# A change to a kernel

A Trainium2 kernel in raw Bass. Each change is traced through the code before it is run; then its result is given, and at the end why.

## The inputs

From the reference program:

~~~python
kernel_name = 'mk_decoder_postln_d2_seqx_r4_aec3b8'
~~~

The reference program's inputs, by name, type and shape:

~~~text
x: float32 [32, 128, 256]
ctx_1024: float32 [32, 128, 256]
mask_BxS2_bk0: bool [32, 128]
L0_attn_a_param: float32 [256]
L0_attn_w_in: float32 [8, 32, 32]
L0_attn_b_in: float32 [8, 32]
L0_attn_w_a: float32 [8, 32, 32]
L0_attn_b_a: float32 [8, 32]
L0_xattn_Wq: float32 [256, 256]
L0_xattn_Wk: float32 [256, 256]
L0_xattn_Wv: float32 [256, 256]
L0_ffn_wg: float32 [256, 8]
L0_ffn_w1: float32 [8, 256, 1024]
L0_ffn_b1: float32 [8, 1024]
L0_ffn_w2: float32 [8, 1024, 256]
L0_ffn_b2: float32 [8, 256]
L1_attn_wq: float32 [256, 2, 128]
L1_attn_wk: float32 [256, 2, 128]
L1_attn_wv: float32 [256, 2, 128]
L1_attn_wo: float32 [2, 128, 256]
L1_xattn_Wq: float32 [256, 256]
L1_xattn_bq: float32 [256]
L1_xattn_Wk: float32 [256, 256]
L1_xattn_bk: float32 [256]
L1_xattn_Wv: float32 [256, 256]
L1_xattn_bv: float32 [256]
L1_xattn_Wo: float32 [256, 256]
L1_xattn_bo: float32 [256]
L1_ffn_hasher_w: float32 [32, 256]
L1_ffn_keys: float32 [64, 32]
L1_ffn_values_down: float32 [64, 256, 32]
L1_ffn_values_up: float32 [64, 32, 256]
L1_ffn_scale: float32 [1]
~~~

## The kernel

This version passes the check below. Parts that the changes do not touch are left out, as marked.

~~~python
from contextlib import ExitStack
import numpy as np
import concourse.bass as bass
from concourse import mybir
F32 = mybir.dt.float32
BF16 = mybir.dt.bfloat16
F32R = mybir.dt.float32r
I32 = mybir.dt.int32
U8 = mybir.dt.uint8
ALU = mybir.AluOpType
ACT = mybir.ActivationFunctionType
AX = mybir.AxisListType.X
P = 128
B, S, D = 32, 128, 256
NC_ = D // P
UB = 2
T = UB * S
# ... lines 18 to 22 left out
SLOTS = E0 * CAP
# ... lines 24 to 79 left out
class Arena:
    def __init__(self, nc, start, tile, size):
        self.nc, self.start, self.tile, self.size, self.at = nc, start, tile, size, 0
    def reset(self, at=0):
        self.at = at
    def take(self, shape, rounded=None):
        n = int(np.prod(shape[1:]))
        if rounded:
            self.at = -(-self.at // 8) * 8
        assert self.at + n <= self.size, (self.at + n, self.size)
        self.at += n
        if rounded:
            return self.view(rounded, self.at - n, shape)
        return self.shaped(self.tile[:, self.at - n:self.at], shape)
    def view(self, name, at, shape):
        n = int(np.prod(shape[1:]))
        tile = self.nc.alloc_sbuf_tensor_at(name, [P, n], F32R, offset=self.start + 4 * at)
        return self.shaped(tile[:, :], shape)
    @staticmethod
    def shaped(ap, shape):
        if len(shape) > 2:
            names = "abcdef"[:len(shape) - 1]
            ap = ap.rearrange("p (" + " ".join(names) + ") -> p " + " ".join(names),
                              **dict(zip(names, shape[1:])))
        return ap
class Unit:
    def __init__(self, i, c, m=2):
        self.i, self.c, self.m = i, c, m
        self.fixed = isinstance(i, int)
    @property
    def n(self):
        return self.c if self.fixed else self.i * self.m + self.c
    def div(self, k):
        return self.c // k if self.fixed else self.i * (self.m // k) + self.c // k
    @property
    def p(self):
        return self.c % 2
    def back(self, k):
        return Unit(self.i, self.c - k, self.m)
    def at(self, k, count):
        u = self.back(k)
        return u if not u.fixed or 0 <= u.n < count else None
def pipelined(eng, count, lag, step, unroll=2, peel=0, first=0, tail=None):
    head = lag + 2
    head += (count - head) % unroll
    for t in range(first, head):
        step(Unit(0, t, unroll))
    with eng.Fori(0, (count - head - peel) // unroll) as i:
        for j in range(unroll):
            step(Unit(i, head + j, unroll))
    for t in range(count - peel, count + (lag if tail is None else tail)):
        step(Unit(0, t, unroll))
def done(eng, sem, u, per=1):
    if u.fixed and u.n < 0:
        return
    eng.wait_ge(sem, (u.n + 1) * per)
def landed(eng, sems, u, per=1):
    if u.fixed and u.n < 0:
        return
    eng.wait_ge(sems[u.p], (u.div(2) + 1) * (16 * per))
def landed4(eng, sems, u, per=1):
    if u.fixed and u.n < 0:
        return
    eng.wait_ge(sems[u.c % 4], (u.div(4) + 1) * (16 * per))
def decoder(nc, a, where, out):
    ctx = ExitStack()
    with ctx:
# ... lines 147 to 149 left out
        def sem(name):
            in_use.append(nc.alloc_semaphore(name))
            return in_use[-1]
        def sem2(name):
            return [sem(name + "_0"), sem(name + "_1")]
        psum = ctx.enter_context(nc.psum_tensor("psum", [P, 8, 512], F32))
        def bank(k):
            return psum[:, k, :]
# ... lines 158 to 160 left out
        cF_d = nc.dram_tensor("cF_d", [UNITS, P, NC_ * T], F32, kind="Internal").ap()
# ... lines 162 to 164 left out
        kv_d = nc.dram_tensor("kv_d", [UNITS, P, 2, NC_ * T], F32, kind="Internal").ap()
# ... lines 166 to 178 left out
        w = {n: arena_w.take([P, NC_, D]) for n in
             ("L0_xattn_Wq", "L0_xattn_Wk", "L0_xattn_Wv", "L1_attn_wq", "L1_attn_wk", "L1_attn_wv",
              "L1_attn_wo", "L1_xattn_Wk", "L1_xattn_Wv")}
# ... lines 182 to 199 left out
        arena_x = Arena(nc, -(-nc.sbuf_base // 32) * 32, sb("arena_x", [P, ARENA_X]), ARENA_X)
# ... lines 201 to 242 left out
        for name in ("L1_xattn_Wq", "L1_xattn_Wk", "L1_xattn_Wv", "L1_xattn_Wo"):
# ... lines 244 to 284 left out
        def setup_sync(sp):
            for dst, src in loads:
                sp.dma_start(dst, src).then_inc(s_const, 16)
            sp.wait_ge(s_zero, 1)
            for dst, src in diag:
                sp.dma_start(dst, src).then_inc(s_const, 16)
# ... lines 291 to 339 left out
        def ln_bn(dve, u, src, stats, sems):
            for b in range(UB):
                ins = nc.vector.bn_stats(stats[:, b, 0:6], src[:, b, :])
# ... lines 343 to 353 left out
        def ln_stats(dve, u, src, stats, sems):
            ln_bn(dve, u, src, stats, sems)
            ln_moments(dve, u, stats, sems)
            ln_eps(dve, u, stats, sems)
        def ln_apply(dve, u, src, dst, stats, sems):
            s_st, s_ag, s_rs, s_out = sems
            done(dve, s_rs, u)
            for b in range(UB):
                ins = nc.vector.tensor_scalar(dst[:, b, :], src[:, b, :], stats[:, b, 6:7], stats[:, b, 8:9],
# ... lines 363 to 368 left out
        def to_feature(dst, src):
            for c in range(NC_):
                for b in range(UB):
                    ins = nc.tensor.transpose(dst[:, c * T + b * S:c * T + (b + 1) * S],
                                              src[:, b, c * P:(c + 1) * P], ident)
            return ins
        def project_features(dst, name, src):
            for m in range(NC_):
                for c in range(NC_):
                    ins = nc.tensor.matmul(dst[:, m * T:(m + 1) * T], w[name][:, c, m * P:(m + 1) * P],
                                           src[:, c, :], start=(c == 0), stop=(c == NC_ - 1))
            return ins
        def project_rows(dst, name, src):
            for b in range(UB):
                for c in range(NC_):
                    ins = nc.tensor.matmul(dst[:, b * D:(b + 1) * D], src[:, c, b * S:(b + 1) * S],
                                           w[name][:, c, :], start=(c == 0), stop=(c == NC_ - 1))
            return ins
# ... lines 387 to 394 left out
        def low_part(dst, src, high):
            return nc.vector.tensor_tensor(dst, src, high.bitcast(F32), ALU.subtract)
# ... lines 397 to 415 left out
        arena_y.reset(12800)
# ... lines 417 to 420 left out
        a_in, a_inc, a_cst = sem2("a_in"), sem2("a_inc"), sem2("a_cst")
# ... lines 422 to 432 left out
        a_st = sem2("a_st")
        A_LAG = 6
        def a_sync(sp):
            def step(t):
                u0, u3, u4, u6 = (t.at(k, UNITS) for k in (0, 3, 4, 6))
                if u0:
                    done(sp, aT_x, u0.back(2))
                    sp.dma_start(A["x"][:, u0.p, :, :], x_u[u0.n]).then_inc(a_in[u0.p], 16)
                if u3:
                    done(sp, aT_c, u3.back(2))
                    sp.dma_start(A["cx"][:, u3.p, :, :], ctx_u[u3.n]).then_inc(a_inc[u3.p], 16)
                if u4:
                    done(sp, a_cF, u4)
                    sp.dma_start(cF_d[u4.n], A["cF"][:, u4.p].rearrange("p c t -> p (c t)")).then_inc(a_cst[u4.p], 16)
                if u6:
                    done(sp, a_x2, u6)
                    sp.dma_start(x2_u[u6.n], A["x2"][:, u6.p, :, :]).then_inc(a_st[u6.p], 16)
                if t.fixed and t.n == 2:
                    for dst, src in late:
                        sp.dma_start(dst, src).then_inc(s_late, 16)
                if t.fixed and t.n == UNITS:
                    m_weights(sp, Unit(0, 0))
                    m_weights(sp, Unit(0, 2))
                if t.fixed and t.n == UNITS + 1:
                    for k in range(2):
                        landed(sp, a_cst, Unit(0, 2 + k))
                    for k in range(4):
                        kv_load(sp, Unit(0, k, 4))
            pipelined(sp, UNITS, A_LAG, step)
        def a_tensor(pe):
            pe.wait_ge(s_vec, 1)
            pe.wait_ge(s_mask, 1)
            def project(dst, name, src, par=False):
                for m in range(NC_):
                    for c in range(NC_):
                        ws = w[name][:, c, m::2] if par else w[name][:, c, m * P:(m + 1) * P]
                        ins = nc.tensor.matmul(dst[:, m * T:(m + 1) * T], ws, src[:, c, :],
                                               start=(c == 0), stop=(c == NC_ - 1))
                return ins
            def step(t):
# ... lines 473 to 550 left out
                if t.fixed and t.n == UNITS + A_LAG - 2:
# ... lines 552 to 554 left out
                    kv_project(pe, Unit(0, 0, 4))
            pipelined(pe, UNITS, A_LAG, step)
        def a_scalar(act):
            act.wait_ge(s_setup, N_SETUP)
            act.wait_ge(a_init, 2)
            def step(t):
# ... lines 561 to 592 left out
                if u6:
                    done(act, aT_x2, u6)
                    done(act, a_logit, u6.back(2))
                    nc.scalar.activation(A["x2F"][:, u6.p], chunks(bank(0)), ACT.Copy).then_inc(a_x2F, 1)
                if u3:
                    done(act, aT_x1, u3)
                    done(act, a_q, u3.back(2))
                    nc.scalar.activation(A["x1F"][:, u3.p], chunks(bank(1)), ACT.Copy).then_inc(a_x1F, 1)
                if u6:
                    done(act, a_logit, u6)
                    nc.scalar.activation(logits[:, bass.ds(u6.n * UB, UB), :],
                                         bank(7)[:, 256:256 + UB * E0].rearrange("p (b e) -> p b e", e=E0),
                                         ACT.Copy).then_inc(a_lg, 1)
                if u4:
                    done(act, a_v, u4)
                    done(act, a_ret, u4.back(2))
                    nc.scalar.activation(A["v"][:, u4.p], seqs(bank(6)), ACT.Copy).then_inc(a_vs, 1)
                if u3:
# ... lines 611 to 613 left out
                    nc.scalar.activation(A["cF"][:, u3.p], chunks(bank(3)), ACT.Copy).then_inc(a_cF, 1)
                if u0:
                    done(act, aT_x, u0)
                    done(act, a_r1, u0.back(2))
                    nc.scalar.activation(A["xF"][:, u0.p], chunks(bank(2)), ACT.Copy).then_inc(a_xF, 1)
            pipelined(act, UNITS, A_LAG, step)
        def a_vector(dve):
            def bc(name, n):
                return table(name)[:, None, :].broadcast_to([P, n, S])
            def xpos(src, cos, sin, t1, t2, s_t):
                q = src.rearrange("p (c b s) -> p c b s", c=NC_, b=UB)
                nc.vector.tensor_tensor(t1.rearrange("p c (b s) -> p (c b) s", b=UB),
                                        src.rearrange("p (n s) -> p n s", s=S), bc(cos, NC_ * UB),
# ... lines 627 to 736 left out
        arena_x.reset()
        R["lane_oh"] = arena_x.take([P, KB, P])
        R["block_id"] = arena_x.take([P, KB, NB + 1])
        KV = {"kv": arena_x.take([P, 4, 2, NC_ * T])}
# ... lines 741 to 753 left out
        arena_y.reset(10240)
        KV["cF"] = arena_y.take([P, 4, NC_, T])
# ... lines 756 to 760 left out
        def r_vector(dve):
# ... lines 762 to 768 left out
            def first_max(src, m, oh):
                then(nc.vector.tensor_reduce(m, src, AX, ALU.max))
                then(nc.vector.tensor_tensor(R["eq"], src, over_e(m), ALU.is_equal))
# ... lines 772 to 822 left out
            for j in range(M_BEFORE):
                split_piece(dve, Unit(0, 0), 0, j)
# ... lines 825 to 832 left out
            pe.wait_ge(r_v, RV_ONEHOT)
            oh = R["oh"].rearrange("p c b e -> p (c b e)")
            nc.tensor.matmul(bank(0), table("before"), oh, start=True, stop=True)
            nc.tensor.matmul(bank(1), table("ones"), oh, start=True, stop=True).then_inc(r_rank, 1)
        def r_slot_rows(pe, part):
            pe.wait_ge(r_oh, 2 * (part + 1))
            n = KB // R_PARTS
            for k in range(part * n, (part + 1) * n):
                ins = nc.tensor.matmul(bank(6)[:, 0:NB + 1], R["lane_oh"][:, k, :], R["block_id"][:, k, :],
                                       start=(k == 0), stop=(k == KB - 1))
            if part == R_PARTS - 1:
# ... lines 844 to 850 stand in the diff
        def kv_project(pe, u):
            landed4(pe, kv_in, u)
            done(pe, kv_s, u.back(2), 2)
            project_features(bank(2 + 2 * u.p), "L1_xattn_Wk", KV["cF"][:, u.c % 4])
            project_rows(bank(3 + 2 * u.p), "L1_xattn_Wv", KV["cF"][:, u.c % 4]).then_inc(kv_p, 1)
        def kv_tensor(pe):
            for s, per in ((a_dec, 1), (a_vs, 1), (a_qr, 1), (a_qp, 2), (a_kt, 2), (a_r2, 1), (a_sc, 1),
                           (a_x1F, 1), (a_x2F, 1), (a_lg, 1)):
                pe.wait_ge(s, UNITS * per)
            for n in range(1, KV_FIRST):
                kv_project(pe, Unit(0, n, 4))
                if n == 1:
                    r_ranks(pe)
                if n == 5:
                    r_slot_rows(pe, 0)
                if n == 6:
# ... lines 867 to 872 stand in the diff
                done(act, kv_p, u)
                landed4(act, kv_st, u.back(4))
                nc.scalar.activation(KV["kv"][:, u.c % 4, 0], bank(2 + 2 * u.p), ACT.Copy).then_inc(kv_s, 1)
                nc.scalar.activation(KV["kv"][:, u.c % 4, 1], bank(3 + 2 * u.p), ACT.Copy).then_inc(kv_s, 1)
            for n in range(KV_FIRST):
                step(Unit(0, n, 4))
        def r_sync(sp):
            sp.wait_ge(s_setup, N_SETUP)
            for k in range(2):
                sp.wait_ge(a_cst[k], 16 * per_parity)
            sp.wait_ge(a_lg, UNITS)
            def step(t):
                u0, u2 = t.at(0, KV_FIRST), t.at(2, KV_FIRST)
                if u0 and u0.n >= 4:
                    kv_load(sp, u0)
                if u2:
                    done(sp, kv_s, u2, 2)
                    sp.dma_start(kv_d[u2.n], KV["kv"][:, u2.c % 4]).then_inc(kv_st[u2.c % 4], 16)
            for n in range(KV_FIRST + 2):
                step(Unit(0, n, 4))
# ... lines 893 to 897 left out
        MT = 512
        MS = MT // P
        TILES = SLOTS // MT
        HC = HID0 // P
        M = {}
        arena_y.reset()
        arena_x.reset()
        M["x"] = arena_x.take([P, 2, MS, D])
        M["y"] = arena_x.take([P, 2, MS, D])
        M["hr"] = arena_x.take([P, 4, MT])
        M["xF"] = arena_x.take([P, 2, 2, NC_, MT], "m_xF_parts")
        M["h"] = arena_x.take([P, 2, HC, MT], "m_h_parts")
        WN = NC_ * HID0
        M["w"] = arena_y.take([P, 2, 2, WN])
        M["w_high"] = arena_y.view("m_w_high", 0, [P, 2, 2, WN])
        M["w1_low"] = arena_y.take([P, 2, WN], "m_w1_low")
        M["w2_low"] = arena_x.take([P, 2, WN], "m_w2_low")
        M["piece"] = arena_y.take([P, WN // 4], "m_piece")
        b1_e = sb("b1_e", [P, 2, HC])
        m_w, m_b1 = sem2("m_w"), sem("m_b1")
# ... lines 918 to 924 stand in the diff
        PIECES, PW = 4, WN // 4
        def m_weights(sp, v):
            buf = (v.c // 2) % 2
            sp.dma_start(M["w"][:, buf, 0].rearrange("p (c h) -> p c h", c=NC_), w1_e[v.div(2)]).then_inc(m_w[buf], 16)
            sp.dma_start(M["w"][:, buf, 1].rearrange("p (c d) -> p c d", c=HC), w2_e[v.div(2)]).then_inc(m_w[buf], 16)
        def m_gpsimd(pool):
            for k in range(2):
                pool.wait_ge(a_st[k], 16 * per_parity)
            pool.wait_ge(r_rows, 1)
            for n in range(TILES):
                u = Unit(0, n)
                done(pool, m_T, u.back(2))
                for q in range(MS):
                    at = n * MS + q
                    nc.gpsimd.indirect_dma_start(
                        out=M["x"][:, u.p, q, :], out_offset=None, in_=x2_d.rearrange("b s d -> (b s) d"),
                        in_offset=bass.IndirectOffsetOnAxis(ap=slot_row[:, at:at + 1], axis=0),
                        ).then_inc(m_in[u.p], 16)
        def m_sync(sp):
            def step(t):
                v = t.back(-2)
                if t.c % 2 == 0 and not (t.fixed and not 2 <= t.n < TILES - 2):
                    done(sp, m_yp, t.back(1))
                    m_weights(sp, v)
                u = t.at(2, TILES)
# ... lines 950 to 955 stand in the diff
            def step(t):
                u = t.at(1, TILES)
                if t.fixed and t.n == 1:
                    for k in range(4):
                        pe.wait_ge(kv_st[k], 16 * ((KV_FIRST + 3 - k) // 4))
                if u:
                    wb = (u.c // 2) % 2
                    w1 = [x.rearrange("p (c h) -> p c h", c=NC_) for x in (M["w_high"][:, wb, 0], M["w1_low"][:, wb])]
                    w2 = [x.rearrange("p (c d) -> p c d", c=HC) for x in (M["w_high"][:, wb, 1], M["w2_low"][:, wb])]
                    pe.wait_ge(m_ws, (u.div(2) + 1) * 2 * PIECES)
                    done(pe, m_xF, u, 2)
                    for m in range(HC):
# ... lines 968 to 971 left out
                        for c in range(NC_):
                            ins = matmul_split(bank(2 + m % 4), [x[:, c, m * P:(m + 1) * P] for x in w1],
                                               [M["xF"][:, u.p, k, c, :] for k in range(2)], c == 0, c == NC_ - 1)
                        ins.then_inc(m_hp, 1)
                u0 = t.at(0, TILES)
                if u0:
                    landed(pe, m_in, u0, MS)
                    done(pe, m_xF, u0.back(1), 2)
                    for c in range(NC_):
                        for q in range(MS):
                            ins = nc.tensor.transpose(bank(c)[:, q * P:(q + 1) * P],
                                                      M["x"][:, u0.p, q, c * P:(c + 1) * P], ident)
                    ins.then_inc(m_T, 1)
                if u:
                    done(pe, m_y, u.back(1), 2)
                    for m in range(HC):
                        pe.wait_ge(m_hl, u.n * HC + (m + 1))
                        for q in range(MS):
                            ins = matmul_split(bank(6 + q // 2)[:, (q % 2) * D:(q % 2 + 1) * D],
                                               [M["h"][:, k, m, q * P:(q + 1) * P] for k in range(2)],
                                               [x[:, m, :] for x in w2], m == 0 and q % 2 == 0, m == HC - 1)
                    ins.then_inc(m_yp, 1)
            pipelined(pe, TILES, 1, step, unroll=4, peel=4)
        def m_scalar(act):
            def step(t):
                u = t.at(1, TILES)
                if u:
                    if u.c % 2 == 0:
                        act.wait_ge(m_b1, u.div(2) + 1)
                    for m in range(HC):
                        if m >= 4:
                            act.wait_ge(m_hl, u.n * HC + m - 3)
                        else:
                            done(act, m_hl, u.back(1), HC)
                        act.wait_ge(m_hp, u.n * HC + (m + 1))
                        nc.scalar.activation(M["hr"][:, m % 4, :], bank(2 + m % 4), ACT.Relu,
                                             bias=b1_e[:, (u.c // 2) % 2, m:m + 1]).then_inc(m_hs, 1)
                        if m == 0:
                            done(act, m_yp, u.back(1))
                        nc.scalar.activation(M["h"][:, 0, m, :], bank(2 + m % 4), ACT.Relu,
                                             bias=b1_e[:, (u.c // 2) % 2, m:m + 1]).then_inc(m_hh, 1)
                u0 = t.at(0, TILES)
                if u0:
                    done(act, m_T, u0)
                    done(act, m_hp, u0.back(2), HC)
                    for c in range(NC_):
                        nc.scalar.activation(M["xF"][:, u0.p, 0, c, :], bank(c), ACT.Copy).then_inc(m_xh, 1)
            pipelined(act, TILES, 1, step, unroll=4, peel=4)
        M_BEFORE = 4
        def split_piece(dve, v, which, k):
            buf, n = (v.c // 2) % 2, v.div(2) * (2 * PIECES) + (which * PIECES + k)
            at = slice(k * PW, (k + 1) * PW)
            low = (M["w1_low"], M["w2_low"])[which][:, buf, at]
            if not (v.fixed and n == 0):
                dve.wait_ge(m_ws, n)
            nc.vector.tensor_copy(M["piece"], M["w"][:, buf, which, at]).then_inc(m_wa, 1)
            dve.wait_ge(m_wa, n + 1)
            low_part(low, M["w"][:, buf, which, at], M["piece"]).then_inc(m_wb, 1)
            dve.wait_ge(m_wb, n + 1)
            nc.vector.tensor_copy(M["w_high"][:, buf, which, at], M["piece"].bitcast(F32)).then_inc(m_ws, 1)
        def m_vector(dve):
            def step(t):
                u = t.at(1, TILES)
                if u:
                    v = u.back(-2)
                    more = not (v.fixed and v.n >= TILES)
# ... lines 1038 to 1042 left out
                    for m in range(HC):
                        if m == 0:
                            done(dve, m_yp, u.back(1))
                        dve.wait_ge(m_hh, u.n * HC + (m + 1))
                        low_part(M["h"][:, 1, m, :], M["hr"][:, m % 4, :], M["h"][:, 0, m, :]).then_inc(m_hl, 1)
# ... lines 1048 to 1051 left out
                u0 = t.at(0, TILES)
                if u0:
                    done(dve, m_hp, u0.back(2), HC)
                    for c in range(NC_):
                        dve.wait_ge(m_xh, u0.n * NC_ + (c + 1))
                        low_part(M["xF"][:, u0.p, 1, c, :], bank(c), M["xF"][:, u0.p, 0, c, :]).then_inc(m_xF, 1)
                if u:
                    done(dve, m_yp, u)
                    landed(dve, m_st, u.back(2))
                    for k in range(2):
                        nc.vector.tensor_tensor(M["y"][:, u.p, 2 * k:2 * k + 2, :], seqs(bank(6 + k)),
                                                b2_b[:, bass.ds(u.div(2), 1), :].broadcast_to([P, 2, D]),
                                                ALU.add).then_inc(m_y, 1)
            for k in range(M_BEFORE, 2 * PIECES):
                split_piece(dve, Unit(0, 0), k // PIECES, k % PIECES)
            pipelined(dve, TILES, 1, step, unroll=4, peel=4)
        add("sync", m_sync)
        add("gpsimd", m_gpsimd)
        add("tensor", m_tensor)
        add("scalar", m_scalar)
        add("vector", m_vector)
# ... lines 1073 to 1078 stand in the diff
        C = {}
        for n in ("x2", "v", "x4"):
            C[n] = arena_y.take([P, 2, UB, D])
        C["x3"] = arena_y.take([P, 4, UB, D])
        C["y"] = arena_y.take([P, 2, TOP0, UB, D])
        C["x3F"] = arena_y.take([P, NC_, T])
        C["q"] = arena_y.take([P, 2, H1, T])
        C["k"] = arena_y.take([P, H1, T])
        C["t2q"] = arena_y.take([P, H1, T])
        C["t2k"] = arena_y.take([P, H1, T])
        C["e"] = arena_y.take([P, 2, UB * H1, S])
# ... lines 1090 to 1097 left out
        C_st3, C_st4 = sb("C_st3", [P, UB, 12]), sb("C_st4", [P, UB, 12])
        c_in, c_y, c_st = sem2("c_in"), sem2("c_y"), sem2("c_st")
        c_idx, c_mix, c_x3T, c_q, c_k, c_v, c_S, c_pT, c_o, c_wo = (
            sem("c_" + n) for n in ("idx", "mix", "x3T", "q", "k", "v", "S", "pT", "o", "wo"))
        c_x3F, c_q2, c_k2, c_vs, c_ex, c_pTs, c_os = (
            sem("c_" + n) for n in ("x3F", "q2", "k2", "vs", "ex", "pTs", "os"))
        c_qt, c_qr, c_kt, c_kr, c_mx, c_sub, c_sum, c_p = (
            sem("c_" + n) for n in ("qt", "qr", "kt", "kr", "mx", "sub", "sum", "p"))
        ln3 = [sem("ln3_" + n) for n in ("st", "ag", "rs", "out")]
        ln4 = [sem("ln4_" + n) for n in ("st", "ag", "rs", "out")]
        c_x3, c_x4 = ln3[3], ln4[3]
# ... lines 1109 to 1143 stand in the diff
                    sp.dma_start(C["x2"][:, u.p], x2_u[u.n]).then_inc(c_in[u.p], 16)
                u = t.at(5, UNITS)
                if u:
                    done(sp, c_x4, u)
                    sp.dma_start(x4_u[u.n], C["x4"][:, u.p]).then_inc(c_st[u.p], 16)
                if t.fixed and t.n == 0:
                    sp.dma_start(X["mask_u8"], a["mask"].rearrange("(a b) s -> a (b s)", a=1)
                                 .broadcast_to([P, B * S])).then_inc(x_mask_in, 16)
                if t.fixed and t.n == UNITS:
                    for k in range(4):
                        sp.wait_ge(kr_st[k], 16 * ((KV_REST + 3 - k) // 4))
                    for k in range(E_EARLY):
                        e_load(sp, Unit(0, k, 4))
# ... lines 1157 to 1169 left out
        def ln_result(act, u, src, dst, stats, sems):
            done(act, sems[2], u, 2)
            for b in range(UB):
                ins = nc.scalar.activation(dst[:, b, :], src[:, b, :], ACT.Identity, scale=stats[:, b, 8:9],
# ... lines 1174 to 1179 left out
            def step(t):
                u, u0, u1, u4 = t.at(0, UNITS), t.at(1, UNITS), t.at(2, UNITS), t.at(5, UNITS)
                if u4:
                    root_and_shift(pool, u4, C_st4, ln4)
                if u:
                    landed(pool, c_y, u.back(2), 4)
                    nc.gpsimd.tensor_copy(c_idx_t[:, u.p], slot_g[:, :, bass.ds(u.n * UB, UB)]).then_inc(c_idx, 1)
                    done(pool, c_idx, u)
                    carry(pool, 2)
                    done(pool, c_mix, u.back(2), 2)
                    carry(pool, 3)
                    for k in range(TOP0):
                        for b in range(UB):
                            nc.gpsimd.indirect_dma_start(
                                out=C["y"][:, u.p, k, b, :], out_offset=None, in_=y_d,
                                in_offset=bass.IndirectOffsetOnAxis(ap=c_idx_t[:, u.p, k, b:b + 1], axis=0),
                                ).then_inc(c_y[u.p], 16)
                if u0:
                    root_and_shift(pool, u0, C_st3, ln3)
                if u1:
                    rope_sum(u1, C["q"][:, u1.p], C["t2q"], c_qt, c_qr)
                    rope_sum(u1, C["k"], C["t2k"], c_kt, c_kr)
            pipelined(pool, UNITS, C_LAG, step, unroll=4)
# ... lines 1203 to 1209 stand in the diff
                for h in range(H1):
                    for c in range(NC_):
                        ins = nc.tensor.matmul(bank(k)[:, h * T:(h + 1) * T], w[name][:, c, h * P:(h + 1) * P],
# ... lines 1213 to 1218 stand in the diff
                    done(pe, c_x3F, u1.back(1))
                    to_feature(bank(0), C["x3"][:, u1.c % 4]).then_inc(c_x3T, 1)
                if u3:
                    done(pe, c_p, u3)
                    done(pe, c_pTs, u3.back(1))
                    for n in range(UB * H1):
                        ins = nc.tensor.transpose(bank(5)[:, n * S:(n + 1) * S], C["e"][:, u3.p, n, :], ident)
                    ins.then_inc(c_pT, 1)
                if u1:
                    done(pe, c_x3F, u1)
# ... lines 1229 to 1264 left out
                    ins.then_inc(c_v, 1)
                if u3:
                    done(pe, c_x4, u3.back(1))
                    done(pe, c_os, u3)
                    for b in range(UB):
                        nc.tensor.matmul(bank(7)[:, b * D:(b + 1) * D], ident, C["x3"][:, u3.c % 4, b, :],
                                         start=True, stop=False)
                        for h in range(H1):
                            ins = nc.tensor.matmul(bank(7)[:, b * D:(b + 1) * D], C["oF"][:, h, b * S:(b + 1) * S],
                                                   w["L1_attn_wo"][:, h, :], start=False, stop=(h == H1 - 1))
# ... lines 1275 to 1282 stand in the diff
                    done(act, c_v, u1.back(1))
                    nc.scalar.activation(C["x3F"], chunks(bank(0)), ACT.Copy).then_inc(c_x3F, 1)
                if u3:
                    done(act, c_pT, u3)
                    done(act, c_o, u3.back(1))
                    nc.scalar.activation(C["pT"], heads(bank(5)), ACT.Copy).then_inc(c_pTs, 1)
                if u4:
                    landed(act, c_st, u4.back(2))
                    ln_result(act, u4, seqs(bank(7)), C["x4"][:, u4.p], C_st4, ln4)
                if u1:
                    done(act, c_q, u1)
                    done(act, c_S, u1.back(2))
                    nc.scalar.activation(C["q"][64:P, u1.p], bank(1)[64:P, :].rearrange("p (h t) -> p h t", h=H1),
                                         ACT.Copy).then_inc(c_q2, 1)
# ... lines 1297 to 1305 left out
                if u3:
                    done(act, c_o, u3)
                    done(act, c_wo, u3.back(1))
                    nc.scalar.activation(C["oF"], chunks(bank(6)), ACT.Copy).then_inc(c_os, 1)
                if u1:
                    done(act, c_k, u1)
                    done(act, c_S, u1.back(1))
                    nc.scalar.activation(C["k"][64:P], bank(2)[64:P, :].rearrange("p (h t) -> p h t", h=H1),
                                         ACT.Copy).then_inc(c_k2, 1)
# ... lines 1315 to 1317 left out
                if u2:
                    done(act, c_sum, u2)
                    for n in range(UB * H1):
                        ins = nc.scalar.activation(C["e"][:, u2.p, n, :], C["e"][:, u2.p, n, :], ACT.Copy,
                                                   scale=C["rec"][:, n:n + 1])
                    ins.then_inc(c_p, 1)
                if u1:
                    done(act, c_v, u1)
                    done(act, c_o, u1.back(2))
                    nc.scalar.activation(C["v"][:, u1.p], seqs(bank(3)), ACT.Copy).then_inc(c_vs, 1)
            pipelined(act, UNITS, C_LAG, step, unroll=4)
        def c_vector(dve):
            def rope_products(src, dst, t2, s_t):
                s3 = heads(src)
# ... lines 1332 to 1387 left out
        arena_x.reset()
# ... lines 1389 to 1411 left out
        x_in, x_st = sem2("x_in"), sem2("x_st")
# ... lines 1413 to 1421 left out
        def seq_done(eng, s, u, b, per=1, k=None):
            if u.fixed and u.n < 0:
                return
            if b < 0:
                u, b = u.back(1), b + 2
                if u.fixed and u.n < 0:
# ... lines 1428 to 1430 left out
        def e_load(sp, u):
# ... lines 1432 to 1437 left out
            sp.dma_start(X["kv"][:, u.p], kv_d[u.n]).then_inc(x_in[u.p], 16)
# ... lines 1439 to 1441 left out
        def e_sync(sp):
            def step(t):
                u = t.at(0, UNITS)
                if u and not (u.fixed and u.n < E_EARLY):
                    e_load(sp, u)
                if t.fixed and t.n == 1:
                    for k in range(2):
                        sp.wait_ge(c_st[k], 16 * per_parity)
                    d_weights(sp)
                u = t.at(4, UNITS)
                if u:
                    e_store(sp, u)
                if t.fixed and t.n == UNITS - 1:
                    d_load(sp, Unit(0, 0, 4))
                    d_load(sp, Unit(0, 1, 4))
            pipelined(sp, UNITS, E_LAG, step, unroll=4, peel=4, tail=E_TAIL)
            e_store(sp, Unit(0, UNITS - 2, 4))
            for part, per in ((x_ks, 4), (x_vs, 1), (x_q, 1), (x_mask, 1), (x_xb, 1)):
                sp.wait_ge(part, UNITS * per)
            d_spread(sp, Unit(0, 0, 4), None)
        def e_gpsimd(pool):
            def step(t):
                u = t.at(3, UNITS)
                if u:
                    rstd(pool, u, X_st, ln5)
                u = t.at(0, UNITS)
                if u:
                    landed(pool, x_in, u, 2)
                    done(pool, x_r, u.back(4))
                    for b in range(UB):
                        ins = nc.gpsimd.tensor_tensor(X["xb"][:, u.c % 4, b, :], X["x4"][:, u.p, b, :], bo_b[:, :],
                                                      ALU.add)
                    ins.then_inc(x_xb, 1)
                    if t.fixed and t.n == 0:
                        pool.wait_ge(x_mask_in, 16)
                    seq_done(pool, x_S, u.back(2), 1)
                    done(pool, x_mkey, u.back(1))
                    carry(pool, 4)
                    nc.gpsimd.tensor_copy(X["mask"][:, u.p, :],
                                          X["mask_u8"][:, bass.ds(u.n * T, T)]).then_inc(x_mask, 1)
                    seq_done(pool, x_ex, u.back(2), 1, 2)
                    done(pool, x_mask, u)
                    carry(pool, 5)
                    nc.gpsimd.tensor_copy(X["mask_key"][:, u.p, :],
                                          mask_key[:, bass.ds(u.n * UB, UB)]).then_inc(x_mkey, 1)
            pipelined(pool, UNITS, E_LAG, step, unroll=4, peel=4, tail=E_TAIL)
        def e_output(pe, u):
            seq_done(pe, x_at, u, 1)
            project_rows(bank(6), "L1_xattn_Wo", X["aF"]).then_inc(x_wo, 1)
        D0, D1 = Unit(0, 0, 4), Unit(0, 1, 4)
        def e_tensor(pe):
# ... lines 1493 to 1544 left out
            def step(t):
                u0, u1, u2, u3 = (t.at(k, UNITS) for k in range(4))
                if t.fixed and t.n == 1:
# ... lines 1548 to 1596 left out
                if u0:
                    done(pe, x_xF, u0)
                    project_features(bank(6), "L1_xattn_Wq", X["x4F"]).then_inc(x_q, 1)
# ... lines 1600 to 1604 left out
        def e_scalar(act):
# ... lines 1606 to 1611 left out
            def less_rows(u, b):
                seq_done(act, x_mxT, u, b)
                seq_done(act, x_less, u.back(1), b, 2)
                nc.scalar.activation(X["mT"][:, b, :], bank(0)[:, 0:P], ACT.Copy).then_inc(x_mT, 1)
            def step(t):
# ... lines 1617 to 1634 left out
                if u0:
# ... lines 1636 to 1645 left out
                    nc.scalar.activation(X["x4F"], chunks(bank(6)), ACT.Copy).then_inc(x_xF, 1)
# ... lines 1647 to 1672 left out
        def e_vector(dve):
# ... lines 1674 to 1696 left out
            def step(t):
# ... lines 1698 to 1728 left out
                if t.fixed and 4 <= t.n < 8:
# ... lines 1730 to 1735 left out
                if t.fixed and UNITS - 4 <= t.n < UNITS:
# ... lines 1737 to 1750 left out
        arena_y.reset()
        arena_w.reset(N_KEEP)
# ... lines 1753 to 1774 left out
        arena_x.reset()
        K["w"] = arena_x.take([P, 2, WH, T])
        assert arena_x.at <= 4608
        arena_x.reset(4608)
# ... lines 1779 to 1782 left out
        d_in, d_st = sem2("d_in"), sem2("d_st")
        d_wst, d_wl = sem("d_wst"), sem2("d_wl")
# ... lines 1785 to 1829 left out
        def d_sync(sp):
            def step(t):
                u0, u1, u2, u3 = (t.at(k, UNITS) for k in range(4))
                if u0:
                    d_load(sp, u0)
                if t.fixed and t.n == 2:
                    e_store(sp, Unit(0, UNITS - 1, 4))
                if u3:
                    done(sp, d_out, u3)
                    sp.dma_start(out_u[u3.n], K["x5"][:, u3.c % 4]).then_inc(d_st[u3.p], 16)
                if u1:
                    d_spread(sp, u1, u2)
# ... lines 1842 to 1844 left out
        def d_gpsimd(pool):
            def step(t):
                u2, u3 = t.at(2, UNITS), t.at(3, UNITS)
                for s in range(SL):
                    if u2:
                        slice_done(pool, d_gh, u2, s)
                        slice_done(pool, d_up, u2, s - 4)
                        nc.gpsimd.tensor_tensor(K["gP"][:, s % 4, 1], K["g"][:, s % 2],
                                                K["gP"][:, s % 4, 0].bitcast(F32), ALU.subtract).then_inc(d_gl, 1)
                    if s == 1 and t.fixed and t.n == 2:
                        rstd(pool, Unit(0, UNITS - 1, 4), X_st, ln5)
                    if s == 3 and u3:
                        rstd(pool, u3, K_st, ln6)
# ... lines 1858 to 1862 left out
        def d_hash(pe, u, k):
            done(pe, d_xF, u)
            if u.fixed and u.n == 1:
# ... lines 1866 to 1880 left out
        def d_weights_turn(pe, u):
            done(pe, d_top, u, N_TOP)
            if u.fixed and u.n == 0:
# ... lines 1884 to 1886 left out
        def d_tensor(pe):
# ... lines 1888 to 1890 left out
            def up(u, s):
                slice_done(pe, d_gl, u, s)
                if u.fixed and u.n == 0 and s == 0:
                    pe.wait_ge(x_r, UNITS)
                if u.fixed and u.n == 1 and s == 0:
                    seq_done(pe, x_at, Unit(0, UNITS - 1), 1)
# ... lines 1897 to 1904 left out
            def step(t):
                u0, u1, u2, u3 = (t.at(k, UNITS) for k in range(4))
                for s in range(SL):
                    if u2:
# ... lines 1909 to 1911 left out
                        if u2.fixed and u2.n == 0 and s == 2:
                            seq_done(pe, x_ex, Unit(0, UNITS - 1), 1, 2)
# ... lines 1914 to 1927 left out
                    if s == 1 and t.fixed and t.n == 2:
                        e_output(pe, Unit(0, UNITS - 1, 4))
# ... lines 1930 to 1938 left out
        def d_take_turned(act, u, k):
# ... lines 1940 to 1942 left out
            nc.scalar.activation(K["x5F"][:, u.p], chunks(bank(k)), ACT.Copy).then_inc(d_xF, 1)
        def d_take_hash(act, u, k):
            done(act, d_h, u)
            done(act, d_sim, u.back(1))
            nc.scalar.activation(K["hF"], bank(k)[0:PD, 0:T], ACT.Copy).then_inc(d_hF, 1)
        def d_take_similar(act, u):
            done(act, d_sim, u)
            done(act, d_top, u.back(1), N_TOP)
            nc.scalar.activation(K["sim"], bank(1)[:, T:T + UB * NE1].rearrange("p (b e) -> p b e", b=UB),
                                 ACT.Copy).then_inc(d_sims, 1)
# ... lines 1953 to 1955 left out
        def d_high_x5(act, u):
            done(act, d_xF, u)
            slice_done(act, d_z, u.back(2), SL - 1)
            nc.scalar.activation(K["x5P"][:, u.p, 0], K["x5F"][:, u.p], ACT.Copy).then_inc(d_xh, 1)
        def d_take_weights(act, u):
            done(act, d_wTp, u)
            done(act, d_wst, u.back(1), 32)
            nc.scalar.activation(K["wT"], bank(1)[:, T + S:T + 2 * S], ACT.Copy).then_inc(d_wT, 1)
        def d_scalar(act):
            def high(u, s):
                slice_done(act, d_g, u, s)
                slice_done(act, d_up, u, s - 4)
                nc.scalar.activation(K["gP"][:, s % 4, 0], K["g"][:, s % 2], ACT.Copy).then_inc(d_gh, 1)
            def step(t):
                u0, u1, u2 = t.at(0, UNITS), t.at(1, UNITS), t.at(2, UNITS)
                for s in range(SL):
                    if u2:
                        slice_done(act, d_z, u2, s)
                        slice_done(act, d_t, u2, s - 2)
                        nc.scalar.activation(K["th"][:, s % 2], bank(2 + s % 4).rearrange("p (k t) -> p k t", k=2),
                                             ACT.Tanh,
                                             scale=0.5).then_inc(d_th, 1)
                        if s >= 1:
                            high(u2, s - 1)
                        if s == SL - 1:
                            high(u2, s)
                    if s == 1 and u1:
                        d_exp(act, u1)
                    if s == 3 and u1:
                        d_high_x5(act, u1)
                    if s == 5 and u1:
                        d_take_weights(act, u1)
                    if s == 5 and u0:
                        d_take_turned(act, u0, 0)
                    if s == 6 and u0:
                        d_take_hash(act, u0, 1)
                    if s == 7 and u0:
                        d_take_similar(act, u0)
            pipelined(act, UNITS, D_LAG, step, unroll=4, first=2)
        def choose(dve, u, part):
# ... lines 1996 to 2003 left out
            if part == 0:
                if u.fixed and u.n == 0:
# ... lines 2006 to 2047 left out
        def d_vector(dve):
            def step(t):
                u1, u2, u3 = t.at(1, UNITS), t.at(2, UNITS), t.at(3, UNITS)
                for s in range(SL):
# ... lines 2052 to 2064 left out
                    if s == 1 and t.fixed and t.n == 2:
                        e_residual(dve, Unit(0, UNITS - 1, 4))
                    if s == 2 and t.fixed and t.n == 2:
                        e_result(dve, Unit(0, UNITS - 1, 4))
# ... lines 2069 to 2108 left out
~~~

## The check

Each version is built for the chip and then run in the instruction-level simulator with its race detector on. The run must end, and the outputs must be finite and agree with the reference within bounds. A version can fail by a data race, a semaphore race, a deadlock, NaN or inf, wrong values, a read of memory that it has not written, or a refusal by the build. The simulator fills memory that was never written with NaN and refuses most reads of bytes that still belong to an earlier tile.

## Change 1, to the kernel above

~~~diff
--- before.py
+++ after.py
@@ -844,7 +844,7 @@
                 ins.then_inc(r_sums, 1)
         kv_in, kv_st = ([sem(f"{n}_{k}") for k in range(4)] for n in ("kv_in", "kv_st"))
         kv_p, kv_s = sem("kv_p"), sem("kv_s")
-        KV_FIRST = 9
+        KV_FIRST, KV_AHEAD, KV_EMPTY = 10, 4, 5
         def kv_load(sp, u):
             done(sp, kv_p, u.back(4))
             sp.dma_start(KV["cF"][:, u.c % 4].rearrange("p c t -> p (c t)"), cF_d[u.n]).then_inc(kv_in[u.c % 4], 16)
@@ -867,6 +867,7 @@
                     r_slot_rows(pe, 1)
                 if n == 7:
                     r_slot_rows(pe, 2)
+                if n == 8:
                     r_slot_rows(pe, 3)
         def kv_scalar(act):
             def step(u):
@@ -918,7 +919,8 @@
         m_in, m_T, m_xh, m_xF = sem2("m_in"), sem("m_T"), sem("m_xh"), sem("m_xF")
         m_hp, m_hs, m_hh, m_hl, m_yp, m_y = (sem("m_" + n) for n in ("hp", "hs", "hh", "hl", "yp", "y"))
         m_wa, m_wb, m_ws = sem("m_wa"), sem("m_wb"), sem("m_ws")
-        m_st = sem2("m_st")
+        m_st, kv_ahead = sem2("m_st"), sem("kv_ahead")
+        KV["cF_ahead"] = arena_x.shaped(arena_x.tile[:, 18432:20480], [P, KV_AHEAD, NC_, T])
         y_t = y_d.rearrange("(n q p) d -> n p q d", p=P, q=MS)
         w1_e = a["L0_ffn_w1"].rearrange("e (c p) h -> e p c h", p=P)
         w2_e = a["L0_ffn_w2"].rearrange("e (c p) d -> e p c d", p=P)
@@ -950,6 +952,11 @@
                 if u:
                     done(sp, m_y, u, 2)
                     sp.dma_start(y_t[u.n], M["y"][:, u.p]).then_inc(m_st[u.p], 16)
+                if t.fixed and t.n == TILES - 1:
+                    done(sp, m_yp, Unit(0, TILES - 3))
+                    for k in range(KV_AHEAD):
+                        sp.dma_start(KV["cF_ahead"][:, k].rearrange("p c t -> p (c t)"),
+                                     cF_d[KV_FIRST + k]).then_inc(kv_ahead, 16)
             pipelined(sp, TILES, 2, step, unroll=4, peel=4)
         def m_tensor(pe):
             pe.wait_ge(kv_s, 2 * KV_FIRST)
@@ -1073,6 +1080,7 @@
         def m_end(sp):
             for k in range(2):
                 sp.wait_ge(m_st[k], 16 * (TILES // 2))
+            sp.wait_ge(kv_ahead, 16 * KV_AHEAD)
         add("sync", m_end)
         run_layer()
         arena_y.reset()
@@ -1109,35 +1117,34 @@
         C_LAG = 5
         KV_REST = UNITS - KV_FIRST
         arena_x.reset(9216)
-        KV["cF_rest"] = arena_x.take([P, KV_REST, NC_, T])
+        KV["cF_rest"] = arena_x.take([P, KV_REST - KV_AHEAD, NC_, T])
         arena_x.reset(13312)
         KV["kv_rest"] = arena_x.take([P, 4, 2, NC_ * T])
-        kr_in, kr_st = [sem(f"kr_in_{k}") for k in range(KV_REST)], [sem(f"kr_st_{k}") for k in range(4)]
+        kr_in, kr_st = [sem(f"kr_in_{k}") for k in range(KV_REST - KV_AHEAD)], [sem(f"kr_st_{k}") for k in range(4)]
         kr_p, kr_s = sem("kr_p"), sem("kr_s")
-        def kv_rest_load(sp, k):
-            sp.dma_start(KV["cF_rest"][:, k].rearrange("p c t -> p (c t)"),
-                         cF_d[KV_FIRST + k]).then_inc(kr_in[k], 16)
-        def kv_rest_tensor(pe):
-            for k in range(KV_REST):
-                pe.wait_ge(kr_in[k], 16)
-                done(pe, kr_s, Unit(0, k - 2), 2)
-                project_features(bank(4 + 2 * (k % 2)), "L1_xattn_Wk", KV["cF_rest"][:, k])
-                project_rows(bank(5 + 2 * (k % 2)), "L1_xattn_Wv", KV["cF_rest"][:, k]).then_inc(kr_p, 1)
-            pe.wait_ge(kr_s, 2 * KV_REST)
-        def kv_rest_scalar(act):
-            for k in range(KV_REST):
-                act.wait_ge(kr_p, k + 1)
-                landed4(act, kr_st, Unit(0, k - 4, 4))
-                for j in range(2):
-                    nc.scalar.activation(KV["kv_rest"][:, k % 4, j], bank(4 + 2 * (k % 2) + j),
-                                         ACT.Copy).then_inc(kr_s, 1)
-                act.wait_ge(kr_s, 2 * (k + 1))
-                act.dma_start(kv_d[KV_FIRST + k], KV["kv_rest"][:, k % 4]).then_inc(kr_st[k % 4], 16)
+        def kv_rest_project(pe, k):
+            if k < KV_AHEAD:
+                src = KV["cF_ahead"][:, k]
+            else:
+                src = KV["cF_rest"][:, k - KV_AHEAD]
+                pe.wait_ge(kr_in[k - KV_AHEAD], 16)
+            done(pe, kr_s, Unit(0, k - 2), 2)
+            project_features(bank(4 + 2 * (k % 2)), "L1_xattn_Wk", src)
+            project_rows(bank(5 + 2 * (k % 2)), "L1_xattn_Wv", src).then_inc(kr_p, 1)
+        def kv_rest_take(act, k):
+            act.wait_ge(kr_p, k + 1)
+            landed4(act, kr_st, Unit(0, k - 4, 4))
+            for j in range(2):
+                nc.scalar.activation(KV["kv_rest"][:, k % 4, j], bank(4 + 2 * (k % 2) + j),
+                                     ACT.Copy).then_inc(kr_s, 1)
+            act.wait_ge(kr_s, 2 * (k + 1))
+            act.dma_start(kv_d[KV_FIRST + k], KV["kv_rest"][:, k % 4]).then_inc(kr_st[k % 4], 16)
         def c_sync(sp):
             def step(t):
-                if t.fixed and t.n < 2:
-                    for k in ((0, 1), range(2, KV_REST))[t.n]:
-                        kv_rest_load(sp, k)
+                if t.fixed and t.n == 2:
+                    for k in range(KV_REST - KV_AHEAD):
+                        sp.dma_start(KV["cF_rest"][:, k].rearrange("p c t -> p (c t)"),
+                                     cF_d[KV_FIRST + KV_AHEAD + k]).then_inc(kr_in[k], 16)
                 u = t.at(0, UNITS)
                 if u:
                     done(sp, c_mix, u.back(2), 2)
@@ -1203,7 +1210,8 @@
         def heads(ap):
             return ap.rearrange("p (n s) -> p n s", s=S)
         def c_tensor(pe):
-            kv_rest_tensor(pe)
+            for k in range(KV_EMPTY):
+                kv_rest_project(pe, k)
             def project(u, k, name, s_out, read):
                 for r in read:
                     done(pe, r, u.back(1))
@@ -1213,6 +1221,10 @@
                                                C["x3F"][:, c, :], start=(c == 0), stop=(c == NC_ - 1))
                 ins.then_inc(s_out, 1)
             def step(t):
+                if t.fixed and t.n == 3:
+                    for k in range(KV_EMPTY, KV_REST):
+                        kv_rest_project(pe, k)
+                    pe.wait_ge(kr_s, 2 * KV_REST)
                 u1, u2, u3 = (t.at(k, UNITS) for k in (2, 3, 4))
                 if u1:
                     done(pe, c_x3, u1)
@@ -1275,8 +1287,12 @@
                     ins.then_inc(c_wo, 1)
             pipelined(pe, UNITS, C_LAG, step, unroll=4)
         def c_scalar(act):
-            kv_rest_scalar(act)
-            def step(t):
+            for k in range(KV_EMPTY):
+                kv_rest_take(act, k)
+            def step(t):
+                if t.fixed and t.n == 3:
+                    for k in range(KV_EMPTY, KV_REST):
+                        kv_rest_take(act, k)
                 u0, u1, u2, u3, u4 = (t.at(k, UNITS) for k in (1, 2, 3, 4, 5))
                 if u1:
                     done(act, c_x3T, u1)
~~~

### Trace

1. Hunks in order.
- KV_FIRST goes 9→10; KV_AHEAD=4 and KV_EMPTY=5 are new.
- `r_slot_rows(pe, 3)` moves from n==7 to n==8 (bank 6, `r_oh`, `r_sums`).
- Semaphore `kv_ahead` and view `cF_ahead` are new, at arena_x floats 18432:20480.
- `m_sync` gains four loads at t.n==TILES-1; `m_end` waits for 64.
- `cF_rest` shrinks to KV_REST-KV_AHEAD units, and `kr_in` likewise; its loads move to t.n==2 of `c_sync`.
- The PE and ScalarE loops over the remaining units split into k<5 at the start and k>=5 at t.n==3 (banks 4 to 7, `kr_p`, `kr_s`, `kr_st`).

2. Counts. B=32 and UB=2 give UNITS=16, so KV_REST=6: units 10..13 ahead, 14 and 15 in `cF_rest`. `m_tensor` waits kv_s≥20, and `kv_scalar` gives 2×10. Its `kv_st` waits are 16*((13-k)//4), or 3,3,2,2 stores; units 0..9 modulo 4 give 3,3,2,2. For `kr_st`, 16*((9-k)//4) is 2,2,1,1, and k=0..5 gives the same. `r_sync` runs t to 11, storing unit 9 at t=11 and loading units 4..9. All agree.

3. Is slot-row part 3 still issued, and does accumulation in bank 6 survive? `range(1, 10)` passes n=5,6,7,8, giving parts 0..3 once each. `kv_project` between them writes banks 2+2p and 3+2p, thus 2..5, and the rank matmuls use 0 and 1. Bank 6 is untouched between parts. Unit 8 on the PE needs kv_in[0] a third time, which SP issues after kv_p≥5, and kv_s≥14; neither depends on slot-row part 3. No cycle.

4. One more unit in the first group: unit 9 reads `KV["cF"]` slot 1, at arena_y 10240 upward. M's w is 2·2·WN. The offset 12800 seen in `arena_y.reset(12800)` fits HID0=1024, WN=2048: w 8192, w1_low to 12288, piece to 12800. So `cF` lies under w1_low buffer 1. Could the DVE split expert 1 into it too soon? The prologue splits touch buffer 0 only. At t=0 the DVE waits m_xh, which follows m_T, which the PE issues after all of `kv_tensor` and after kv_s≥20. Buffer 1 is split from t=1 on, behind that chain.

5. What lies at arena_x 18432:20480 during M? Sum in floats: x 2048, y 4096, hr 6144, xF 10240, h (2·8·512=8192) 18432, w2_low 4096 to 22528. So `cF_ahead` is exactly w2_low buffer 0. It fits inside the arena, since w2_low already reached 22528. Size 4·2·256=2048 matches the view.

6. Is buffer 0 dead when SP writes it? Experts take two tiles each (`w1_e[v.div(2)]`). With an even E0 (its value is left out; weights in buffer (c//2)%2 and loops unrolled by 4 suit it), tiles TILES-2 and TILES-1 use buffer 1. The last buffer 0 tile is TILES-3. `done(sp, m_yp, Unit(0, TILES - 3))` waits m_yp≥TILES-2, and m_yp is on the last matmul of that tile; the Trainium skill's tensor page states that matmuls complete in program order. DVE writes of buffer 0 come before it through m_ws. Does the DVE write buffer 0 again? v=u+2, and `more` is false at v.n>=TILES, so the last split goes to tiles TILES-2/TILES-1, buffer 1. The lines consuming `more` are left out, but nothing printed writes further.

7. Does that SP step run, and does it stall? peel=4 makes t=TILES-1 fixed. Its u is TILES-3, already waited by `done(sp, m_y, u, 2)`, so the extra wait is already met. Source cF_d: all stores are covered by the a_cst waits in `r_sync` on the same SP queue.

8. `kv_ahead` receives 4×16 and is waited only at its full 64. The PE reads `cF_ahead` in C with no wait. What orders it? `m_end` holds SP until 64, then `run_layer()` closes the layer. That body is left out; but the printed C gpsimd step for unit 0 gathers from y_d into arena_y without waiting for m_st, which requires a barrier there. The PE read leans on the same boundary.

9. Does anything in C write 18432:20480 before the PE has read k=0..3? `cF_rest` is 9216 to 10240 and `kv_rest` 13312 to 17408. `X["mask_u8"]` is loaded at t.n==0 and needs 1024 floats; its address is in omitted lines, so it cannot be placed. A slot at 17408..18432 would just fit, but that is no evidence. Loads into X at t.n==UNITS follow the kr_st waits, which imply every kr_p.

10. `cF_rest` loads at t==2: C_LAG=5 gives head 7+(16-7)%4=8, so t=2 is fixed. Does SP block before it? At t=0,1 `done(sp, c_mix, u.back(2), 2)` returns for negative units, and the loads precede that wait at t=2. k=0,1 load cF_d[14], cF_d[15] into kr_in[0], kr_in[1]. PE k=4 waits kr_in[0] and reads slot 0; k=5 waits kr_in[1] and reads slot 1. No cycle with SP.

11. PSUM after the removed `kr_s` wait. The PE ends the early part having waited only kr_s≥6 (k=4 waits unit 2). Units 3 (banks 6,7) and 4 (banks 4,5) may still be being read. PE t=2 first transposes into bank 0, not involved. It then waits `done(pe, c_x3F, u1)`. ScalarE writes x3F after `kv_rest_take` of k=4, which itself waits kr_s≥10. So any bank 4 or 5 write after that wait is ordered; the printed pT write to bank 5 comes later still.

12. k=5 at t=3 writes banks 6 and 7, after `done(pe, kr_s, Unit(0, 3), 2)`, kr_s≥8. The printed C users of 6 and 7 are u3 (t≥4) on the PE and u4 (t≥5) on ScalarE. `pe.wait_ge(kr_s, 12)` closes t=3's block first. Bank 4, perhaps holding unit 0's scores, is not touched by k=5.

13. Deadlock at t=3? PE waits kr_s 12; ScalarE must finish its t=2. Its printed u1 work there needs x3T, q, k, v of unit 0, issued by the PE at t=2, and its u0 work needs LN3 of unit 1 from DVE and GpSimd. In turn `kv_rest_take(5)` waits kr_p≥6, issued before the PE's final wait. kr_st[1]≥16 comes from k=1. Both engines insert at the same boundary, so the order matches.

14. Slot reuse in `kv_rest`: k=4 and 5 wait kr_st[0] and [1] at 16, from k=0 and 1. kv_d[14] and [15] are stored, then loaded after all kr_st.

15. Weighing: counts, banks and order close on printed lines. The riskiest new access is the SP load of `cF_ahead` over w2_low buffer 0, closed by `done(sp, m_yp, Unit(0, TILES - 3))`, with the PE's later read closed by the `kv_ahead` wait before `run_layer()`. What remains open is the unseen place of `mask_u8`, and of the left-out C tiles in arena_y. The forecast is a pass.

Verdict before the run: it passes the check (chance of passing: 80 in 100).

### Result

The version passed the check. It also gave the right result on a Trainium2 chip.

## Why change 1 passed

A near version read memory that it had not written, or went out of bounds:

~~~text
RuntimeError: Attempt to read data for sbuf tensor arena_x (id: 22) accessed memory that's potentially conflicting with
  - m_w2_low_53 (line 96, 
~~~

From that version to this one:

~~~diff
--- before.py
+++ after.py
@@ -921,4 +921,5 @@
         m_wa, m_wb, m_ws = sem("m_wa"), sem("m_wb"), sem("m_ws")
         m_st, kv_ahead = sem2("m_st"), sem("kv_ahead")
+        KV["cF_ahead"] = arena_x.shaped(arena_x.tile[:, 18432:20480], [P, KV_AHEAD, NC_, T])
         y_t = y_d.rearrange("(n q p) d -> n p q d", p=P, q=MS)
         w1_e = a["L0_ffn_w1"].rearrange("e (c p) h -> e p c h", p=P)
@@ -955,5 +956,5 @@
                     done(sp, m_yp, Unit(0, TILES - 3))
                     for k in range(KV_AHEAD):
-                        sp.dma_start(M["w2_low"][:, 0].rearrange("p (k n) -> p k n", k=KV_AHEAD)[:, k].bitcast(F32),
+                        sp.dma_start(KV["cF_ahead"][:, k].rearrange("p c t -> p (c t)"),
                                      cF_d[KV_FIRST + k]).then_inc(kv_ahead, 16)
             pipelined(sp, TILES, 2, step, unroll=4, peel=4)
@@ -1118,6 +1119,4 @@
         arena_x.reset(9216)
         KV["cF_rest"] = arena_x.take([P, KV_REST - KV_AHEAD, NC_, T])
-        arena_x.reset(18432)
-        KV["cF_ahead"] = arena_x.take([P, KV_AHEAD, NC_, T])
         arena_x.reset(13312)
         KV["kv_rest"] = arena_x.take([P, 4, 2, NC_ * T])
~~~

The easiest place to break is the reuse of floats 18432:20480 of `arena_x`. They are also buffer 0 of `M["w2_low"]`, a separate tensor named `m_w2_low`.

Three things keep it right:
- Time: `done(sp, m_yp, Unit(0, TILES - 3))` waits for the last matmul that reads buffer 0, given an even E0.
- Arrival: `sp.wait_ge(kv_ahead, 16 * KV_AHEAD)` takes the full 64 before the layer ends.
- Name: `KV["cF_ahead"] = arena_x.shaped(arena_x.tile[:, 18432:20480], ...)` makes the DMA write and the PE read go through `arena_x`.

The near version loaded the same bytes at the same moment, but through `M["w2_low"][:, 0]...bitcast(F32)`, and the PE read them through an `arena_x` view taken at 18432. The last writer was therefore the other tensor. The message says so: a read of `arena_x` conflicts with `m_w2_low_53`. It is cut off and names no reading instruction; `kv_rest_project` for k below 4 is the likely one.

The rule comes from the check and its message: most reads of bytes must be under the tensor that last wrote them. Address and order are equal in both versions, so likely only the checker objects; the near version on a chip is not run.

The trace in hindsight. The forecast was right. Steps 5 to 8 decided it, with space, time and arrival of the `cF_ahead` load. Recounted, 18432, 22528, 64, kr_s 6, 8, 10 and 12, and head 8 all hold. One statement in step 12 is incomplete: ScalarE also reads bank 6 for `C["oF"]` under u3, thus from t=4, not only bank 7 under u4 from t=5. That read still comes after the t=3 block, so the conclusion stands. One gap: steps 5 and 15 treat `cF_ahead` and `m_w2_low` only as equal addresses and never ask under which tensor the bytes are written and read, which is where the near version failed. Step 6 rests on an unprinted E0 and the left-out use of `more`, step 8 on the body of `run_layer`, step 9 on the unseen place of `mask_u8`, and step 12's remark on bank 4 is a guess. The pass settles these doubts for the simulator, and the chip gave the right result too.

To carry over. When a load is moved early into bytes that a second named tensor overlays, check both that the old readers are finished and that the new write uses the same tensor as the later read.
